# A change to a kernel

A Trainium2 kernel in raw Bass. Each change is traced through the code before it is run; then its result is given, and at the end why.

## The inputs

The reference program's inputs, by name, type and shape:

~~~text
x: float32 [4, 512, 256]
ctx_1024: float32 [4, 512, 256]
L0_xattn_Wq: float32 [256, 256]
L0_xattn_bq: float32 [256]
L0_xattn_Wk: float32 [256, 256]
L0_xattn_bk: float32 [256]
L0_xattn_Wv: float32 [256, 256]
L0_xattn_bv: float32 [256]
L0_xattn_Wo: float32 [256, 256]
L0_xattn_bo: float32 [256]
L0_ffn_norm_w: float32 [256]
L0_ffn_wq: float32 [256, 2048]
L0_ffn_keys: float32 [8, 64, 2, 128]
L0_ffn_expert_down: float32 [4096, 256]
L0_ffn_expert_up: float32 [4096, 256]
~~~

## The kernel

This version passes the check below. Parts that the changes do not touch are left out, as marked.

~~~python
import numpy as np
import concourse.bass as bass
from concourse import mybir
from contextlib import ExitStack
F32 = mybir.dt.float32
BF16 = mybir.dt.bfloat16
I32 = mybir.dt.int32
U32 = mybir.dt.uint32
ALU = mybir.AluOpType
ACT = mybir.ActivationFunctionType
AX = mybir.AxisListType
B, S, D = 4, 512, 256
NT = B * S
P = 128
KD = D // P
H, DK = 16, 16
HG = 4
NG = B * H // HG
TB = S // P
# ... lines 20 to 23 left out
MR = 2
EPS = 1e-5
FH, NK, TOPK = 8, 64, 16
NE = NK * NK
HP = FH * 2
JL = NE // P
TILES = NT // P
CH = 2
TC = CH * P
TK = 16
BPT = P // TK
PAIR = 2
# ... lines 36 to 39 left out
for _a, _n in enumerate(ROWS):
# ... lines 41 to 48 left out
        self.tensor, self.words, self.at = tensor, words, 0
    def take(self, words, dt=F32):
        a = self.at
        self.at += (words + 7) // 8 * 8
        assert self.at <= self.words, self.at
        v = self.tensor[:, a:a + words]
        return v if dt == F32 else v.bitcast(dt)
def build(nc, x, ctx_in, Wq, bq, Wk, bk, Wv, bv, Wo, bo, norm_w, wq, keys, down, up, out):
    ctx = ExitStack()
    with ctx:
        def sem(name):
            return ctx.enter_context(nc.semaphore(name))
# ... lines 61 to 67 left out
        mem = Arena(ctx.enter_context(nc.sbuf_tensor("mem", [P, WORDS], F32)), WORDS)
        psum = [ctx.enter_context(nc.psum_tensor(f"bank{i}", [P, 512], F32)) for i in range(8)]
# ... lines 70 to 88 left out
        wpos = mem.take(P)
        wres = mem.take(P)
        tok = mem.take(5 * P // 2, BF16).rearrange("p (c n) -> p c n", c=5)
# ... lines 92 to 98 stand in the diff
        cT = mem.take(KD * S).rearrange("p (k t) -> p k t", k=KD)
        proj = [mem.take(S) for _ in range(2)]
        rest = mem.take(S)
        part = [mem.take(3 * S // 2, BF16).rearrange("p (c t) -> p c t", c=3) for _ in range(2)]
        qst = [mem.take(HG * S // 2, BF16).rearrange("p (h t) -> p h t", h=HG) for _ in range(4)]
# ... lines 104 to 109 stand in the diff
        x1 = [mem.take(CH * D).rearrange("p (t d) -> p t d", t=CH) for _ in range(2)]
        y_sb = [mem.take(CH * D).rearrange("p (t d) -> p t d", t=CH) for _ in range(2)]
        rest_own = y_sb[0].rearrange("p t d -> p (t d)")
        xnT = [mem.take(KD * TC).rearrange("p (k t) -> p k t", k=KD) for _ in range(2)]
        w_sb = [mem.take(KD * D).rearrange("p (k n) -> p k n", k=KD) for _ in range(4)]
        Wq_sb, Wk_sb, Wv_sb, Wo_sb = w_sb
        bqk = mem.take(2 * KD).rearrange("p (w k) -> p w k", w=2)
        nw = mem.take(KD)
# ... lines 118 to 127 stand in the diff
        rstd = [mem.take(TB) for _ in range(2)]
        half = mem.take(TB)
        half_exp = mem.take(1)
# ... lines 131 to 145 stand in the diff
        oj = [mem.take(JL * TK // 2, BF16).rearrange("p (a c t) -> p a c t", a=TP, c=JL) for _ in range(2)]
# ... lines 147 to 157 stand in the diff
            n = n_tiles * len(TASKS)
            return [(first + t * (steps - first) // n, t // len(TASKS), *TASKS[t % len(TASKS)]) for t in range(n)]
# ... lines 160 to 166 stand in the diff
                  (0, "proj", (0, 1)), (0, "proj", (0, 2)), (0, "proj", (0, 3)), (0, "v", (0, 0)), (0, "v", (0, 1))]
        plan = []
        for g in range(SLOTS):
            b, r = g // HG, g % HG
# ... lines 171 to 185 left out
            if g % 2 == 0 and g >= choice_start(0):
# ... lines 187 to 189 left out
                if 1 <= tile <= NA:
                    ev.append((6, "tok", tile - 1))
            if g < JL // 2:
                ev.append((7, "down", g))
# ... lines 194 to 200 stand in the diff
            e = order[(name, index)]
            return e % 2, e // 2, psum[6 + e % 2]
        def wait_taken(eng, name, index):
            bank, n, _ = place(name, index)
            eng.wait_ge(misc_read[bank], n + 1)
        def wait_filled(eng, name, index):
            bank, n, ps = place(name, index)
            eng.wait_ge(misc_full[bank], n + 1)
            return ps, misc_read[bank]
# ... lines 210 to 230 left out
        pv_done = sem("pv_done")
        o_ev = sem("o_ev")
        nrm = sem("nrm")
        x_bo = sem("x_bo")
        e_stat = sem("e_stat")
        e_scale = sem("e_scale")
        e_fin = sem("e_fin")
        e_out = sem("e_out")
        x1_wr = [sem(f"x1_wr{i}") for i in range(2)]
        xn_wr = [sem(f"xn_wr{i}") for i in range(2)]
# ... lines 241 to 247 stand in the diff
        econst = sem("econst")
        iconst = sem("iconst")
        pcd = sem("pcd")
# ... lines 251 to 266 left out
        tok_wr = sem("tok_wr")
# ... lines 268 to 284 left out
        def parts_ready(eng, b, n):
            if b == 0 and n % 2:
                eng.wait_ge(split_own, 4 * (n // 2 + 1))
            else:
                eng.wait_ge(split, 4 * (pool_splits(b, n) + 1))
        def sim_filled(eng, tile):
            if isinstance(tile, int) and tile < NA:
                if tile >= 0:
                    wait_filled(eng, "sim", (tile, 1))
            else:
                eng.wait_ge(sim_mm, tile * 2 - (2 * NA - 2))
        def sim_taken(eng, tile):
            if isinstance(tile, int) and tile < NA:
                wait_taken(eng, "sim", (tile, 0))
                wait_taken(eng, "sim", (tile, 1))
            else:
                eng.wait_ge(sim_ev, tile * 2 - (2 * NA - 2))
        def tok_filled(eng, tile):
            if isinstance(tile, int) and tile < NA:
                if tile >= 0:
# ... lines 305 to 311 stand in the diff
            elif isinstance(c, int) and c < 16:
                if c >= 0:
                    eng.wait_ge(ow_rdy, c + 1 - sum(o < c for o in OWN))
            else:
                eng.wait_ge(ow_rdy, c + (1 - len(OWN)))
        def product_made(eng, k, q):
            if q % 2:
                eng.wait_ge(m_pool, k * 8 + (q // 2 + 1))
            else:
                eng.wait_ge(m_rdy, k * 8 + (q // 2 + 1))
        def at_least(eng, s, value):
            if isinstance(value, int) and value <= 0:
                return
            eng.wait_ge(s, value)
        class Steps:
# ... lines 327 to 332 left out
            def after(self, n):
                self.eng.wait_ge(self.s, n)
# ... lines 335 to 337 left out
            def restart(self):
                if self.n:
                    self.after(self.n)
                    self.eng.sem_clear(self.s)
# ... lines 342 to 361 stand in the diff
                par = (0 if kk0 is None else kk0) + sl
                now = {"tasks": [(t0 + t, kind, i) for s, t, kind, i in tasks if s == x],
                       "fetch": [t0 + (t + 1) for s, t, kind, i in tasks if s == x and (kind, i) == ("search", 4)],
                       "mult": [(t0 + (t + 1), x - s) for s, t, kind, i in tasks
                                if x - s in (0, 1) and (kind, i) == ("choose", 3)],
                       "sums": [(t0 + t, 2 * i // FH) for s, t, kind, i in tasks if s + 1 == x and kind == "search" and
# ... lines 368 to 374 stand in the diff
                now["turned"] = turned
                yield x % 16, k0 + sl, par % 2, kk, now
        def back(k, par, kk, q, lag):
# ... lines 378 to 387 left out
        def _(sp):
            def load_weight(n, src, done):
                sp.dma_start(w_sb[n], src.rearrange("(k p) n -> p k n", p=P)).then_inc(done, 16)
            def load_x(b):
                if b >= 3:
                    wait_taken(sp, "o", (b - 3, 1))
                sp.dma_start(x_sb[b % 3], x[b].rearrange("(t p) d -> p t d", p=P)).then_inc(x_ld[b % 3], 16)
# ... lines 395 to 401 left out
            def load_stacks(g):
# ... lines 403 to 405 left out
                if g >= 4:
                    sp.wait_ge(pv_done, 4 * (g - 3))
# ... lines 408 to 428 left out
            def store_half(b, e):
                n = 2 * b + e
                rows = slice(b * S + e * TC, b * S + (e + 1) * TC)
                sp.wait_ge(e_out, 2 * (n + 1))
                sp.dma_start(x1_d[rows, :].rearrange("(t p) d -> p t d", p=P), x1[e]).then_inc(x1_wr[e], 16)
                wait_taken(sp, "yT", (b, e))
                sp.dma_start(xn_d[:, :, rows], xnT[e]).then_inc(xn_wr[e], 16)
                if n == HBN - 1:
                    sp.dma_start(xn_d[:, :, NT:NT + P], xnT[e][:, :, TC - P:TC]).then_inc(xn_wr[e], 16)
            def load_sim_input(tile):
                if not isinstance(tile, int) or tile > 0:
                    sim_filled(sp, tile - 1)
                sp.dma_start(xs, xn_d[:, :, bass.ds(tile * P, P)]).then_inc(xs_ld, 16)
            def store_choice(tile):
                if isinstance(tile, int) and tile < NA:
                    wait_taken(sp, "tok", tile)
                else:
                    sp.wait_ge(tok_ev, tile - (NA - 1))
                sp.dma_start(tok_d[bass.ds(tile * P, P), :], tokS.rearrange("p b c t -> p (b c t)")).then_inc(tok_wr, 16)
# ... lines 448 to 458 left out
            sp.dma_start(bo_sb, bo.rearrange("(o n) -> o n", o=1).to_broadcast([P, D])).then_inc(o_ld, 16)
# ... lines 460 to 467 left out
            for g in range(SLOTS):
# ... lines 469 to 482 left out
                if g < JL // 2:
                    wait_taken(sp, "down", g)
                    sp.dma_start(downT_d[:, :, 2 * g:2 * g + 2, :], dT[g % 2]).then_inc(dT_wr[g % 2], 16)
                tile = (g + 1 - choice_start(0)) // 2
                if g == choice_start(tile) - 1 and 0 <= tile < NA:
                    for e in range(2):
                        sp.wait_ge(xn_wr[e], 16 * (tile // TB + 1))
# ... lines 490 to 503 stand in the diff
                    block_weighed(sp, (tile - 3) * BPT - 2)
# ... lines 505 to 521 stand in the diff
                          .then_inc(xr_ld, 16)
                    if q == 2 and on(kk, -1, 6):
                        at_least(sp, g_mm, k * 16)
                        sp.dma_start(xm[1 - par], xn_d[:, :, bass.ds((k + 1) * TC, TC)]).then_inc(xm_ld[1 - par], 16)
# ... lines 526 to 540 left out
        def _(pool):
# ... lines 542 to 544 left out
            nc.gpsimd.memset(place_of[:, 0:1], NK << LOW).then_inc(econst, 1)
# ... lines 546 to 548 left out
            nc.gpsimd.iota(pcode, pattern=[[0, FH], [1, NC]], base=8, channel_multiplier=0).then_inc(econst, 1)
# ... lines 550 to 583 left out
            def weight_parts(v):
                w, c = wpos, tok
                pool.wait_ge(dec_w, v + 1)
                tok_filled(pool, v - 1)
                steps.all()
                n = steps.count(nc.gpsimd.tensor_tensor(w, wf, one.to_broadcast([P, P]), ALU.mult))
                steps.after(n)
                n = steps.count(nc.gpsimd.tensor_scalar(w, w, 0.0, None, ALU.max))
                steps.after(n)
                n = steps.count(nc.gpsimd.tensor_copy(c[:, 2, :], w))
                steps.after(n)
                n = steps.count(nc.gpsimd.tensor_tensor(wres, w, c[:, 2, :], ALU.subtract))
                steps.after(n)
                n = steps.count(nc.gpsimd.tensor_copy(c[:, 3, :], wres))
                steps.after(n)
                nc.gpsimd.tensor_tensor(c[:, 4, :], wres, c[:, 3, :], ALU.subtract).then_inc(wsp, 1)
# ... lines 600 to 617 left out
            def second_scale(n):
                a, r, v1, v2, v3, s2 = chain
                base = 6 * n
                pool.wait_ge(e_stat, 4 * (n + 1))
                if n:
                    pool.wait_ge(e_out, 2 * n)
                nc.gpsimd.tensor_scalar(a, mve[:, :, 1], EPS, None, ALU.add).then_inc(e_scale, 1)
                pool.wait_ge(e_scale, base + 1)
                nc.gpsimd.tensor_tensor(r, a, half[:, 0:CH], ALU.pow).then_inc(e_scale, 1)
                pool.wait_ge(e_scale, base + 2)
                nc.gpsimd.tensor_tensor(v1, mve[:, :, 1], r, ALU.mult).then_inc(e_scale, 1)
                pool.wait_ge(e_scale, base + 3)
                nc.gpsimd.tensor_tensor(v2, v1, r, ALU.mult).then_inc(e_scale, 1)
                pool.wait_ge(e_scale, base + 4)
                nc.gpsimd.tensor_scalar(v3, v2, EPS, None, ALU.add).then_inc(e_scale, 1)
                pool.wait_ge(e_scale, base + 5)
                nc.gpsimd.tensor_tensor(v2, v3, half[:, 0:CH], ALU.pow).then_inc(e_scale, 1)
                pool.wait_ge(e_scale, base + 6)
                nc.gpsimd.tensor_tensor(s2, v2, r, ALU.mult).then_inc(e_fin, 1)
# ... lines 637 to 644 left out
            for i in range(4):
                pool.wait_ge(consts, 5 + i)
                nc.gpsimd.memset(kst[i][SK:SK + MR], 1.0).then_inc(consts, 1)
# ... lines 648 to 652 left out
            numbers = p_sb[2].rearrange("p h t -> p (h t)")[:, 0:P * PAIR].bitcast(I32).rearrange("p (c t) -> p c t", c=P)
            nc.gpsimd.iota(numbers, pattern=[[1, P], [0, PAIR]], base=0, channel_multiplier=0).then_inc(iconst, 1)
            pool.wait_ge(iconst, 1)
            nc.gpsimd.tensor_copy(iota, numbers).then_inc(iconst, 1)
            for g in range(SLOTS):
# ... lines 658 to 660 left out
                ends = g == choice_start(tile) + 1 and 0 <= tile < NA
# ... lines 662 to 671 left out
                        split_projection(b + 1, n)
                if r == 2 and b >= 1:
                    second_scale(2 * (b - 1))
# ... lines 675 to 685 stand in the diff
                i0, i1 = weighing(q, tokT[2 * (1 - par) + q // BPT])
                nc.gpsimd.tensor_tensor(ow[q % 2], i0, i1, ALU.mult).then_inc(ow_rdy, 1)
            def weigh_hidden(k, par, q):
# ... lines 689 to 691 left out
                nc.gpsimd.tensor_tensor(gm[q % 4], gm[q % 4], coef[par][:, 2 * q:2 * q + 2, :], ALU.mult)\
                  .then_inc(m_pool, 1)
            def run(*where):
# ... lines 695 to 700 stand in the diff
                    for tile, half in now["sums"]:
                        candidates(tile, half)
                    for tile in now["numbers"]:
                        expert_numbers(tile)
                    for tile, kind, i in now["tasks"]:
# ... lines 706 to 712 stand in the diff
            act.wait_ge(consts, 2)
            nc.scalar.activation(half_exp, ones[:, 0:1], ACT.Exp).then_inc(table, 1)
            def take(name, index):
# ... lines 716 to 718 left out
                if name in ("xT", "cT"):
# ... lines 720 to 722 left out
                    nc.scalar.copy(dst[:, :, e * TC:(e + 1) * TC], src).then_inc(done, 1)
# ... lines 724 to 731 left out
                elif name == "v":
                    b, e = index
                    if b >= 2:
                        act.wait_ge(pv_done, 16 * (b - 1))
# ... lines 736 to 741 left out
                elif name == "max":
                    if index >= 2:
                        act.wait_ge(mr_wr[index % 2], 16 * (index // 2))
                    nc.scalar.copy(mrow[index % 2][0:MR * HG, :], ps[0:MR * HG, 0:S // 2].bitcast(BF16)).then_inc(done, 1)
# ... lines 746 to 753 left out
                elif name == "yT":
# ... lines 755 to 757 left out
                    if b >= 1:
                        act.wait_ge(xn_wr[e], 16 * b)
# ... lines 760 to 763 left out
                elif name == "down":
                    src = ps[:, :].rearrange("p (k j e) -> p k j e", k=KD, j=2)
                    if index >= 2:
                        act.wait_ge(dT_wr[index % 2], 16 * (index // 2))
                    nc.scalar.copy(dT[index % 2], src).then_inc(done, 1)
                elif name == "sim":
                    tile, n = index
                    if tile and n == 0:
                        act.wait_ge(st1, FH * tile)
                    nc.scalar.copy(sim[:, n * 512:(n + 1) * 512], ps[:, :]).then_inc(done, 1)
                elif name == "tok":
                    if index:
                        act.wait_ge(tok_wr, 16 * index)
                    nc.scalar.copy(tokS, ps[:, 0:5 * P // 2].bitcast(BF16).rearrange("p (c b t) -> p b c t", c=5, b=BPT))\
                      .then_inc(done, 1)
                elif name == "wqT":
                    if index >= 1:
                        wait_taken(act, "wqk", index - 1)
                    nc.scalar.copy(wqT, ps[:, :].rearrange("p (c k f) -> p c k f", c=2, k=KD)).then_inc(done, 1)
                elif name == "kyT":
                    nc.scalar.copy(kyT, ps[:, 0:2 * NK].rearrange("p (c n) -> p c n", c=2)).then_inc(done, 1)
                elif name == "wqk":
                    src = ps[:, 0:KD * 2 * NK].rearrange("p (k n) -> p k n", k=KD)
                    nc.scalar.copy(wqk[:, :, index * 2 * NK:(index + 1) * 2 * NK], src).then_inc(done, 1)
                else:
                    raise ValueError(name)
            def probabilities(g, i):
# ... lines 791 to 793 left out
                if quad >= 3 and hh == 0:
                    act.wait_ge(pv_done, quad - 2)
                if quad == 2 and hh == 0:
# ... lines 797 to 819 stand in the diff
                    at_least(act, st1, tile * FH)
                nc.scalar.copy(sim[:, n * 512:(n + 1) * 512], psum[0][:, :]).then_inc(sim_ev, 1)
            def take_tok(tile):
                tok_filled(act, tile)
                act.wait_ge(tok_wr, tile * 16)
                nc.scalar.copy(tokS, psum[1][:, 0:5 * P // 2].bitcast(BF16).rearrange("p (c b t) -> p b c t", c=5, b=BPT))\
# ... lines 826 to 832 stand in the diff
                else:
                    nc.scalar.activation(bank, bank, ACT.Gelu).then_inc(g_act, 1)
            def take_coef(k, par, q):
# ... lines 836 to 839 left out
                src = psum[2 + q % 2][:, :].rearrange("p (t j) -> p j t", j=JL)
                nc.scalar.copy(coef[1 - par][:, :, q * TK:(q + 1) * TK], src).then_inc(c_ev, 1)
# ... lines 842 to 849 stand in the diff
                        gelu(k * 16 + q, q)
# ... lines 851 to 856 stand in the diff
                        take_tok(tile)
                    for tile, n in now["mult"]:
                        take_sim(tile, n)
            runs(act, run)
        @block.vector
        def _(dve):
# ... lines 863 to 880 left out
            def max_parts(g):
# ... lines 882 to 887 left out
                nc.vector.tensor_tensor(mres, n, m[:, :, 0, :], ALU.subtract).then_inc(mp_done, 1)
                dve.wait_ge(mp_done, 3 * g + 2)
                nc.vector.tensor_copy(m[:, :, 1, :], mres).then_inc(mp_done, 1)
            def normalise(g):
                ps, done = wait_filled(dve, "oT", g)
                if g >= 4 and g % 4 == 0:
                    wait_filled(dve, "aT", (g // 4 - 1, 1))
                v = ps[:, :].rearrange("p (t h c) -> p t h c", t=TB, h=HG)
                if g:
                    wait_taken(dve, "oT", g - 1)
                nc.vector.reciprocal(rden, v[:, :, :, DK]).then_inc(nrm, 1)
                dve.wait_ge(nrm, g + 1)
                r = g % HG
                o = attn[:, :, r * HG * DK:(r + 1) * HG * DK].rearrange("p t (h c) -> p t h c", h=HG)
                nc.vector.tensor_tensor(o, v[:, :, :, 0:DK], rden.unsqueeze(3).to_broadcast([P, TB, HG, DK]), ALU.mult)\
                  .then_inc(done, 1)
            def residual(b, e):
                n = 2 * b + e
                ps, done = wait_filled(dve, "o", (b, e))
                dve.wait_ge(x_bo, b + 1)
                if b:
                    dve.wait_ge(x1_wr[e], 16 * b)
                nc.vector.tensor_tensor(x1[e], ps[:, :].rearrange("p (t d) -> p t d", t=CH),
                                        x_sb[b % 3][:, e * CH:(e + 1) * CH, :], ALU.add).then_inc(done, 1)
                wait_taken(dve, "o", (b, e))
                for t in range(CH):
                    nc.vector.bn_stats(st6e[:, t, :], x1[e][:, t, :]).then_inc(e_stat, 1)
                if n:
                    dve.wait_ge(e_fin, n)
                for t in range(CH):
                    dve.wait_ge(e_stat, 4 * n + t + 1)
                    nc.vector.bn_aggr(mve[:, t, :], st6e[:, t, :]).then_inc(e_stat, 1)
            def second_norm(b, e):
                n = 2 * b + e
                if n == 0:
                    dve.wait_ge(split_own, 8)
                dve.wait_ge(e_fin, n + 1)
                dve.wait_ge(e_stat, 4 * (n + 1))
                if b:
                    wait_filled(dve, "yT", (b - 1, e))
                for t in range(CH):
                    nc.vector.tensor_scalar(y_sb[e][:, t, :], x1[e][:, t, :], mve[:, t, 0:1], chain[5][:, t:t + 1],
                                            ALU.subtract, ALU.mult).then_inc(e_out, 1)
# ... lines 931 to 1011 left out
            def choose_experts(tile, kind, i):
                if kind == "search":
                    search(tile, i)
                elif kind == "candidates":
                    return
                elif kind == "choose":
                    choose(tile, i)
                elif kind == "keys":
                    make_keys(tile)
                else:
                    extract(i)
                    if i == 3:
                        decode(tile)
# ... lines 1025 to 1040 left out
            for g in range(SLOTS):
                b, r = g // HG, g % HG
                for i in range(16):
# ... lines 1044 to 1058 left out
                    if r == 2 and b >= 1 and i in (13, 15):
                        second_norm(b - 1, (i - 13) // 2)
                    for tile, kind, n in choice.get((g, i), []):
# ... lines 1062 to 1074 stand in the diff
                    dve.wait_ge(tokT_ld[r], ((k + 1) * 2 + q // BPT) * 4 + (16 - 4 * r))
                at_least(dve, c_mm, c - 1)
                block_weighed(dve, c - 2)
# ... lines 1078 to 1088 left out
                    nc.vector.tensor_tensor(ow[q % 2], i0, i1, ALU.mult).then_inc(ow_own, 1)
            def weigh_hidden(k, par, q):
                dve.wait_ge(g_act, k * 16 + (q + 1))
# ... lines 1092 to 1098 stand in the diff
                dve.wait_ge(xr_ld, k * 16)
                nc.vector.tensor_tensor(xr, psum[1][:, :].rearrange("p (t d) -> p t d", t=CH), xr, ALU.add)\
                  .then_inc(fin_add, 1)
            def run(*where):
                for q, k, par, kk, now in walk(*where):
# ... lines 1104 to 1109 stand in the diff
                        choose_experts(*task)
# ... lines 1111 to 1117 stand in the diff
            def mm(o, l, r, first=True, last=True):
                return nc.tensor.matmul(o, l, r, start=first, stop=last)
            def turn(o, i, ident):
                return nc.tensor.transpose(o, i, ident)
            def event(name, index):
                bank, n, ps = place(name, index)
                if n:
                    pe.wait_ge(misc_read[bank], n)
                if name in ("xT", "cT"):
# ... lines 1127 to 1132 left out
                    for k in range(KD):
                        for t in range(CH):
                            last = turn(ps[:, k * TC + t * P:k * TC + (t + 1) * P],
                                        src[:, e * CH + t, k * P:(k + 1) * P], identf)
                elif name == "proj":
# ... lines 1138 to 1143 left out
                    for k in range(KD):
                        last = mm(ps[:, :], w[:, k, n4 // 2 * P:(n4 // 2 + 1) * P], src[:, k, :], k == 0, k == KD - 1)
                elif name == "v":
# ... lines 1147 to 1150 left out
                    for t in range(CH):
                        o = ps[:, t * D:(t + 1) * D]
                        for k in range(KD):
                            last = mm(o, cT[:, k, (e * CH + t) * P:(e * CH + t + 1) * P], Wv_sb[:, k, :], k == 0, k == KD - 1)
                elif name == "max":
# ... lines 1156 to 1158 left out
                    for t in range(TB):
                        last = turn(psb[0:MR * HG, t * P:(t + 1) * P], mpart[g % 2][:, t].rearrange("p c h -> p (c h)"), identb)
                elif name == "oT":
                    g = index
                    pe.wait_ge(o_ev, g + 1)
                    for t in range(TB):
                        last = turn(ps[:, t * P:(t + 1) * P], oT[g % 2][:, t * P:(t + 1) * P], identf)
                elif name == "aT":
# ... lines 1167 to 1169 left out
                    for k in range(KD):
                        for t in range(CH):
                            last = turn(ps[:, k * TC + t * P:k * TC + (t + 1) * P],
# ... lines 1173 to 1206 left out
                elif name == "wqk":
                    wait_taken(pe, "wqT", index)
                    wait_taken(pe, "kyT", index)
                    for k in range(KD):
                        for c in range(2):
                            last = mm(ps[:, (k * 2 + c) * NK:(k * 2 + c + 1) * NK], wqT[:, c, k, :], kyT[:, c, :])
                elif name == "sim":
# ... lines 1214 to 1218 left out
                    for k in range(KD):
                        last = mm(ps[:, :], xs[:, k, :], wqk[:, k, n * 512:(n + 1) * 512], k == 0, k == KD - 1)
                elif name == "tok":
# ... lines 1222 to 1224 left out
                    for c in range(5):
                        last = turn(psb[:, c * P:(c + 1) * P], tok[:, c, :], identb)
                last.then_inc(misc_full[bank], 1)
            def scores(g, i):
# ... lines 1229 to 1234 left out
                mm(psum[n % 3][:, :], qst[g % 4][0:SK, hh, t * P:(t + 1) * P], kst[g % 4][0:SK, hh, :]).then_inc(s_full, 1)
# ... lines 1236 to 1244 left out
            def values(quad):
                g, t = quad // TB, quad % TB
                b, r = g // HG, g % HG
                pe.wait_ge(p_ready, 4 * (quad + 1))
                if t == 0:
                    if g:
                        pe.wait_ge(o_ev, g)
                    wait_taken(pe, "v", (b, 0))
                    wait_taken(pe, "v", (b, 1))
                for hh in range(HG):
                    last = mm(psum[5][32 * hh:32 * hh + 32, :], v_sb[b % 2][:, t, r * HG + hh, :], p_sb[quad % 3][:, hh, :],
                              t == 0, t == TB - 1)
                last.then_inc(pv_done, 1)
# ... lines 1258 to 1261 left out
            for g in range(SLOTS):
                for i in range(16):
# ... lines 1264 to 1266 left out
                        turned_scores(g - 2, i)
                    if g < NG:
                        scores(g, i)
# ... lines 1270 to 1278 stand in the diff
                at_least(pe, sim_ev, tile * 2 + (n - 2 * NA))
                for k in range(KD):
                    last = mm(psum[0][:, :], xs[:, k, :], wqk[:, k, n * 512:(n + 1) * 512], k == 0, k == KD - 1)
                last.then_inc(sim_mm, 1)
            def turn_numbers(tile, k, q):
# ... lines 1284 to 1288 left out
                for c in range(5):
                    last = turn(psb[:, c * P:(c + 1) * P], tok[:, c, :], identb)
                last.then_inc(tok_mm, 1)
            def coefficients(k, q):
# ... lines 1293 to 1296 left out
                for t in range(TK):
                    for w in range(3):
                        a, e = t // PAIR, t % PAIR
                        last = mm(psum[2 + q % 2][:, t * JL:(t + 1) * JL], oh[q % 2][:, a, :, e], ow[q % 2][:, w, a, :, e],
                                  w == 0, w == 2)
                last.then_inc(c_mm, 1)
# ... lines 1303 to 1308 stand in the diff
                    at_least(pe, g_act, k * 16 + (q - 1))
                else:
# ... lines 1311 to 1317 stand in the diff
                if kk == 0 and q % 4 == 0:
                    pe.wait_ge(up_ld[q // 4], 16)
# ... lines 1320 to 1322 left out
                for j in range(2):
                    for c in range(KD):
                        last = mm(psum[6][:, c * TC:(c + 1) * TC], up_sb[:, 2 * q + j, c * P:(c + 1) * P], gm[q % 4][:, j, :],
                                  q == 0 and j == 0 and c == 0, q == 15 and j == 1 and c == KD - 1)
                last.then_inc(o_mm, 1)
            def turn_output(k, turned):
                pe.wait_ge(ot_ev, k)
                at_least(pe, tok_ev, turned - (NA - 1))
                at_least(pe, fin_add, k - 1)
                for t in range(CH):
# ... lines 1333 to 1340 stand in the diff
                        hidden(k, kk, par, q)
# ... lines 1342 to 1347 stand in the diff
                    for tile in now["turn"]:
                        turn_numbers(tile, k, q)
                    if q == 3 and on(kk, 1, 8):
                        turn_output(k, now["turned"])
                    for tile, n in now["mult"]:
                        similarities(tile, n)
# ... lines 1354 to 1357 left out
def kernel(**inputs):
# ... lines 1359 to 1362 left out
    for name in _INS:
        a = np.ascontiguousarray(inputs[name])
        arrays[f"in_{name}"] = a
        args.append(nc.dram_tensor(f"in_{name}", a.shape, mybir.dt.from_np(a.dtype), kind="ExternalInput").ap())
# ... lines 1367 to 1370 left out
~~~

## The check

Each version is built for the chip and then run in the instruction-level simulator with its race detector on. The run must end, and the outputs must be finite and agree with the reference within bounds. A version can fail by a data race, a semaphore race, a deadlock, NaN or inf, wrong values, a read of memory that it has not written, or a refusal by the build. The simulator fills memory that was never written with NaN and refuses most reads of bytes that still belong to an earlier tile. The race detector takes semaphore waits and drains, with what follows from them, as order. Queue order serves between TensorE's matmuls and transposes, except in the row-tile case below; on another engine it does not order a compute instruction's write after an earlier compute instruction's read, whatever the distance. It also counts as data races, when nothing orders them, two engines on one PSUM bank and 32-partition quadrant, reads included; two matmuls from different row tiles of one tiling mode into one bank and quadrant; and two Pool instructions in which different Q7 cores both read or both write the same 16 partitions, the cores being counted from each operand's start partition. A wait on an engine's compute instruction covers its earlier compute instructions. Most reads of SBUF or PSUM bytes last written under another tensor's name are refused, padding included.

## Change 1, to the kernel above

~~~diff
--- before.py
+++ after.py
@@ -92,7 +92,6 @@
         tokS = mem.take(5 * P // 2, BF16).rearrange("p (b c t) -> p b c t", b=BPT, c=5)
         iota = mem.take(P * PAIR // 2, BF16).rearrange("p (c t) -> p c t", c=P)
         mark = mem.at
-        x_sb = [mem.take(TB * D).rearrange("p (t d) -> p t d", t=TB) for _ in range(3)]
         c_sb = [mem.take(TB * D).rearrange("p (t d) -> p t d", t=TB) for _ in range(2)]
         xn_sb = mem.take(TB * D).rearrange("p (t d) -> p t d", t=TB)
         xT = mem.take(KD * S).rearrange("p (k t) -> p k t", k=KD)
@@ -104,6 +103,18 @@
         kst = [mem.take(HG * S // 2, BF16).rearrange("p (h t) -> p h t", h=HG) for _ in range(4)]
         v_sb = [mem.take(TB * H * 32).rearrange("p (t h c) -> p t h c", t=TB, h=H) for _ in range(2)]
         p_sb = [mem.take(HG * S).rearrange("p (h t) -> p h t", h=HG) for _ in range(3)]
+        nmx = [mem.take(TB * HG).rearrange("p (t h) -> p t h", t=TB) for _ in range(2)]
+        mres = mem.take(TB * HG).rearrange("p (t h) -> p t h", t=TB)
+        mpart = [mem.take(TB * MR * HG // 2, BF16).rearrange("p (t c h) -> p t c h", t=TB, c=MR) for _ in range(2)]
+        mrow = [mem.take(S // 2, BF16) for _ in range(2)]
+        dn_sb = [mem.take(2 * D).rearrange("p (j d) -> p j d", j=2) for _ in range(2)]
+        dT = [mem.take(KD * 2 * P).rearrange("p (k j e) -> p k j e", k=KD, j=2) for _ in range(2)]
+        wq_sb = [mem.take(KD * 2 * P).rearrange("p (k n) -> p k n", k=KD) for _ in range(2)]
+        ky_sb = [mem.take(2 * P).rearrange("p (c d) -> p c d", c=2) for _ in range(2)]
+        wqT = mem.take(2 * KD * P).rearrange("p (c k f) -> p c k f", c=2, k=KD)
+        kyT = mem.take(2 * NK).rearrange("p (c n) -> p c n", c=2)
+        tail = mem.at
+        x_sb = [mem.take(TB * D).rearrange("p (t d) -> p t d", t=TB) for _ in range(3)]
         oT = [mem.take(S) for _ in range(2)]
         attn = mem.take(TB * D).rearrange("p (t d) -> p t d", t=TB)
         aT = mem.take(KD * S).rearrange("p (k t) -> p k t", k=KD)
@@ -118,10 +129,6 @@
         bvT = mem.take(KD)
         bo_sb = mem.take(D)
         ones = mem.take(P)
-        nmx = [mem.take(TB * HG).rearrange("p (t h) -> p t h", t=TB) for _ in range(2)]
-        mres = mem.take(TB * HG).rearrange("p (t h) -> p t h", t=TB)
-        mpart = [mem.take(TB * MR * HG // 2, BF16).rearrange("p (t c h) -> p t c h", t=TB, c=MR) for _ in range(2)]
-        mrow = [mem.take(S // 2, BF16) for _ in range(2)]
         rden = mem.take(TB * HG).rearrange("p (t h) -> p t h", t=TB)
         st6 = mem.take(TB * 6).rearrange("p (t c) -> p t c", t=TB)
         mv = mem.take(TB * 2).rearrange("p (t c) -> p t c", t=TB)
@@ -131,15 +138,8 @@
         st6e = mem.take(CH * 6).rearrange("p (t c) -> p t c", t=CH)
         mve = mem.take(CH * 2).rearrange("p (t c) -> p t c", t=CH)
         chain = [mem.take(CH) for _ in range(6)]
-        dn_sb = [mem.take(2 * D).rearrange("p (j d) -> p j d", j=2) for _ in range(2)]
-        dT = [mem.take(KD * 2 * P).rearrange("p (k j e) -> p k j e", k=KD, j=2) for _ in range(2)]
-        wq_sb = [mem.take(KD * 2 * P).rearrange("p (k n) -> p k n", k=KD) for _ in range(2)]
-        ky_sb = [mem.take(2 * P).rearrange("p (c d) -> p c d", c=2) for _ in range(2)]
-        wqT = mem.take(2 * KD * P).rearrange("p (c k f) -> p c k f", c=2, k=KD)
-        kyT = mem.take(2 * NK).rearrange("p (c n) -> p c n", c=2)
         mem.at = mark
-        downT = mem.take(KD * JL * P).rearrange("p (k j e) -> p k j e", k=KD, j=JL)
-        up_sb = mem.take(JL * D).rearrange("p (j d) -> p j d", j=JL)
+        tokT = [mem.take(5 * P // 2, BF16).rearrange("p (b c t) -> p b c t", b=BPT, c=5) for _ in range(4)]
         coef = [mem.take(JL * TC).rearrange("p (j t) -> p j t", j=JL) for _ in range(2)]
         xm = [mem.take(KD * TC).rearrange("p (k t) -> p k t", k=KD) for _ in range(2)]
         oh = [mem.take(P * TK // 2, BF16).rearrange("p (a c t) -> p a c t", a=TP, c=P) for _ in range(2)]
@@ -147,11 +147,14 @@
         ow = [mem.take(3 * JL * TK // 2, BF16).rearrange("p (w a c t) -> p w a c t", w=3, a=TP, c=JL)
               for _ in range(2)]
         gm = [mem.take(2 * TC).rearrange("p (j t) -> p j t", j=2) for _ in range(4)]
-        tokT = [mem.take(5 * P // 2, BF16).rearrange("p (b c t) -> p b c t", b=BPT, c=5) for _ in range(4)]
+        assert mem.at <= tail
+        downT = mem.take(KD * JL * P).rearrange("p (k j e) -> p k j e", k=KD, j=JL)
+        up_sb = mem.take(JL * D).rearrange("p (j d) -> p j d", j=JL)
         outT = mem.take(KD * TC).rearrange("p (k t) -> p k t", k=KD)
         xr = mem.take(CH * D).rearrange("p (t d) -> p t d", t=CH)
-        SLOTS = NG + 5
-        NA = 6
+        SLOTS = NG + 2
+        NA = 5
+        LAST = NA - 1
         TASKS = ([("search", h) for h in range(FH)] +  [("choose", s) for s in range(4)] +
                  [("keys", 0)] + [("extract", s) for s in range(4)])
         def spread(n_tiles, first, steps):
@@ -160,7 +163,9 @@
         def choice_start(tile):
             return 2 * HG + 2 * tile
         choice = {}
-        for _t in range(NA):
+        for _n in range(FH):
+            choice.setdefault((choice_start(LAST) + (4 + 7 * _n // 2) // 16, (4 + 7 * _n // 2) % 16), []).append((LAST, *TASKS[_n]))
+        for _t in range(LAST):
             for _s, _, _kind, _i in spread(1, 5, 32):
                 choice.setdefault((choice_start(_t) + _s // 16, _s % 16), []).append((_t, _kind, _i))
         before = [(0, "xT", (0, 0)), (0, "xT", (0, 1)), (0, "cT", (0, 0)), (0, "cT", (0, 1)), (0, "proj", (0, 0)),
@@ -194,7 +199,10 @@
             if g < HP // 2:
                 ev += [(9, "wqT", g), (10, "kyT", g), (15, "wqk", g)]
             plan.append(sorted(ev, key=lambda e: e[0]))
-        order = {(n, i): e for e, (_, n, i) in enumerate(before + [e for s in plan for e in s])}
+        END = [(0, "oT", NG - 1), (0, "aT", (B - 1, 0)), (0, "aT", (B - 1, 1)), (0, "o", (B - 1, 0)), (0, "o", (B - 1, 1)),
+               (4, "yT", (B - 1, 0)), (5, "yT", (B - 1, 1)), (13, "tok", LAST)]
+        SIM_AT = (2, 4)
+        order = {(n, i): e for e, (_, n, i) in enumerate(before + [e for s in plan for e in s] + END)}
         misc_full = [sem("misc_full0"), sem("misc_full1")]
         misc_read = [sem("misc_read0"), sem("misc_read1")]
         def place(name, index):
@@ -241,7 +249,6 @@
         dT_wr = [sem(f"dT_wr{i}") for i in range(2)]
         dn_ld = [sem(f"dn_ld{i}") for i in range(2)]
         wq_ld = [sem(f"wq_ld{i}") for i in range(2)]
-        phase = sem("phase")
         HBN = 8
         dt_ld = [sem(f"dt_ld{i}") for i in range(4)]
         up_ld = [sem(f"up_ld{i}") for i in range(4)]
@@ -305,7 +312,7 @@
                     wait_filled(eng, "tok", tile)
             else:
                 eng.wait_ge(tok_mm, tile - (NA - 1))
-        OWN = [q for q in range(16) if q % 3 != 0]
+        OWN = [q for q in range(16) if q % 3 == 2]
         def block_weighed(eng, c):
             if isinstance(c, int) and c in OWN:
                 eng.wait_ge(ow_own, OWN.index(c) + 1)
@@ -342,20 +349,19 @@
                     self.n = 0
         def runs(eng, run):
             run(-1, 3, NA, 4, -1)
-            with eng.Fori(0, 2) as i:
-                run(i * 2 + 2, 2, i * 3 + (NA + 4), 3, None)
+            run(2, 4, NA + 4, TILES - NA - 4, 2)
             run(6, 1, TILES, 0, 6)
             run(7, 1, TILES, 0, 7)
             run(8, 1, TILES, 0, 8)
         def on(k, lo, hi):
             return k is None or lo <= k <= hi
-        FEW = 5
+        FEW = 3
         def walk(k0, n_slots, t0, n_tiles, kk0):
             tasks = spread(n_tiles, 0, 16 * n_slots)
             if kk0 == -1:
-                tasks = [(16 * n // FEW if n < FEW else 16 + 32 * (n - FEW) // (len(tasks) - FEW), *tasks[n][1:])
+                tasks = [(11 + 5 * n // FEW if n < FEW else 16 + 32 * (n - FEW) // (len(tasks) - FEW), *tasks[n][1:])
                          for n in range(len(tasks))]
-            turned = t0 - 2 if kk0 in (None, 6) else t0 - 1
+            turned = t0 - 2 if kk0 in (2, 6) else t0 - 1
             for x in range(16 * n_slots):
                 sl = x // 16
                 kk = None if kk0 is None else kk0 + sl
@@ -368,7 +374,7 @@
                                 2 * (i + 1) % FH == 0],
                        "numbers": [t0 + t for s, t, kind, i in tasks if s + 1 == x and (kind, i) == ("choose", 0)],
                        "turn": [t0 + t for s, t, kind, i in tasks if s + 3 == x and (kind, i) == ("extract", 3)]}
-                if x == 2 and kk0 in (None, 6):
+                if x == 2 and kk0 in (2, 6):
                     now["turn"].insert(0, t0 - 1)
                 if now["turn"]:
                     turned = now["turn"][-1]
@@ -490,14 +496,6 @@
                     load_sim_input(tile)
                 if g == choice_start(tile) and 1 <= tile <= NA:
                     store_choice(tile - 1)
-            for s in (*x1_wr, xn_wr[0]):
-                sp.wait_ge(s, 16 * B)
-            sp.wait_ge(xn_wr[1], 16 * (B + 1))
-            for s in dT_wr:
-                sp.wait_ge(s, 16 * (JL // 4))
-            sp.wait_ge(tok_wr, 16 * NA)
-            sp.sem_inc(phase, 1)
-            sp.wait_ge(phase, 5)
             def load_choice(tile, r):
                 if isinstance(tile, int):
                     block_weighed(sp, (tile - 3) * BPT - 1)
@@ -505,17 +503,41 @@
                     at_least(sp, oh_rdy, (tile - 3) * BPT * 2)
                 sp.wait_ge(tok_wr, (tile + 1) * 16)
                 sp.dma_start(tokT[r].rearrange("p b c t -> p (b c t)"), tok_d[bass.ds(tile * P, P), :]).then_inc(tokT_ld[r], 16)
-            load_choice(0, 0)
-            load_sim_input(NA)
-            load_choice(1, 1)
             JQ = JL // 4
-            for i in range(4):
+            def load_down(i):
                 sp.dma_start(downT[:, :, i * JQ:(i + 1) * JQ, :], downT_d[:, :, i * JQ:(i + 1) * JQ, :]).then_inc(dt_ld[i], 16)
-            for i in range(4):
+            def load_up(i):
                 src = up.rearrange("(p j) d -> p j d", j=JL)[:, i * JQ:(i + 1) * JQ, :]
                 sp.dma_start(up_sb[:, i * JQ:(i + 1) * JQ, :], src).then_inc(up_ld[i], 16)
+            for d in dT_wr:
+                sp.wait_ge(d, 16 * (JL // 4))
+            sp.wait_ge(pv_done, 4 * NG)
+            load_choice(0, 0)
+            load_choice(1, 1)
+            load_sim_input(NA)
+            load_down(0)
+            load_down(1)
+            def end(q):
+                if q == 4:
+                    store_half(B - 1, 0)
+                    store_half(B - 1, 1)
+                if q == 5:
+                    for d in x1_wr:
+                        sp.wait_ge(d, 16 * B)
+                    sp.wait_ge(xn_wr[0], 16 * B)
+                    sp.wait_ge(xn_wr[1], 16 * (B + 1))
+                    load_up(0)
+                    load_down(2)
+                    load_up(1)
+                    load_down(3)
+                    load_up(2)
+                    load_up(3)
+                if q == 13:
+                    store_choice(LAST)
             def run(*where):
                 for q, k, par, kk, now in walk(*where):
+                    if kk == -1:
+                        end(q)
                     if q == 0 and on(kk, 1, 8):
                         at_least(sp, out_wr, (k - 1) * 16)
                         sp.dma_start(xr, x1_d[bass.ds((k - 1) * TC, TC), :].rearrange("(t p) d -> p t d", p=P))\
@@ -675,11 +697,13 @@
                     second_scale(2 * (b - 1) + 1)
                 if r == 3 and b < B:
                     shift_x(b)
-                if ends:
+                if ends and tile != LAST:
                     weight_parts(tile)
-            pool.wait_ge(e_fin, 2 * B)
-            pool.sem_inc(phase, 1)
-            pool.wait_ge(phase, 5)
+            def end(q):
+                if q in (0, 1):
+                    second_scale(2 * (B - 1) + q)
+                if q == 9:
+                    weight_parts(LAST)
             def weigh(c, par, q):
                 pool.wait_ge(oh_rdy, c * 2 + 1)
                 at_least(pool, c_mm, c - 1)
@@ -695,6 +719,8 @@
                 for q, k, par, kk, now in walk(*where):
                     if on(kk, -1, 6) and not (kk == -1 and q in OWN):
                         weigh((k + 1) * 16 + q, par, q)
+                    if kk == -1:
+                        end(q)
                     k1, p1, kk1, q1 = back(k, par, kk, q, 1)
                     if on(kk1, 0, 7) and q1 % 2:
                         weigh_hidden(k1, p1, q1)
@@ -706,7 +732,6 @@
                         if (kind, i) == ("extract", 3):
                             weight_parts(tile)
                 steps.restart()
-            steps.restart()
             runs(pool, run)
         @block.scalar
         def _(act):
@@ -797,23 +822,23 @@
                     act.wait_ge(iconst, 2)
                 nc.scalar.activation(p_sb[quad % 3][:, hh, :], psum[3 + n % 2][:, :], ACT.Exp, scale=DK ** -0.5)\
                   .then_inc(p_ready, 1)
+            def take_average(g):
+                act.wait_ge(pv_done, 4 * (g + 1))
+                if g >= 2:
+                    bank, n, _ = place("oT", g - 2)
+                    act.wait_ge(misc_full[bank], n + 1)
+                nc.scalar.copy(oT[g % 2], psum[5][:, :]).then_inc(o_ev, 1)
             for _, name, index in before:
                 take(name, index)
             for g in range(SLOTS):
                 for i in range(16):
                     if 2 <= g < NG + 2:
                         probabilities(g - 2, i)
-                    if i == 2 and 3 <= g < NG + 3:
-                        act.wait_ge(pv_done, 4 * (g - 2))
-                        if g >= 5:
-                            bank, n, _ = place("oT", g - 5)
-                            act.wait_ge(misc_full[bank], n + 1)
-                        nc.scalar.copy(oT[(g - 3) % 2], psum[5][:, :]).then_inc(o_ev, 1)
+                    if i == 2 and g >= 3:
+                        take_average(g - 3)
                     for _, name, index in [e for e in plan[g] if e[0] == i]:
                         take(name, index)
-            wait_taken(act, "yT", (B - 1, 1))
-            act.sem_inc(phase, 1)
-            act.wait_ge(phase, 5)
+            take_average(NG - 1)
             def take_sim(tile, n):
                 act.wait_ge(sim_mm, tile * 2 - (2 * NA - 1 - n))
                 if n == 0:
@@ -826,7 +851,7 @@
                   .then_inc(tok_ev, 1)
             def gelu(g, q):
                 act.wait_ge(g_mm, g + 1)
-                bank = psum[4 + q % 2][:, :]
+                bank = psum[4 + 3 * (q % 2)][:, :]
                 if q % 2:
                     at_least(act, o_mm, g - 3)
                     nc.scalar.activation(gm[q % 4], bank.rearrange("p (j t) -> p j t", j=2), ACT.Gelu).then_inc(g_act, 1)
@@ -842,8 +867,11 @@
             def take_out(k):
                 act.wait_ge(o_mm, k * 16)
                 nc.scalar.copy(outT, psum[6][:, :].rearrange("p (k t) -> p k t", k=KD)).then_inc(ot_ev, 1)
-            take_sim(NA, 0)
-            take_sim(NA, 1)
+            def end(q):
+                for _, name, index in [e for e in END if e[0] == q]:
+                    take(name, index)
+                if q - 1 in SIM_AT:
+                    take_sim(NA, SIM_AT.index(q - 1))
             def run(*where):
                 for q, k, par, kk, now in walk(*where):
                     if on(kk, 0, 7):
@@ -851,6 +879,8 @@
                     k1, p1, kk1, q1 = back(k, par, kk, q, 1)
                     if on(kk1, -1, 6):
                         take_coef(k1, p1, q1)
+                    if kk == -1:
+                        end(q)
                     if q == 2 and on(kk, 1, 8):
                         take_out(k)
                     for tile in now["turn"]:
@@ -1062,13 +1092,19 @@
                         if (kind, n) == ("search", 0):
                             steps.restart()
                         choose_experts(tile, kind, n)
-            dve.wait_ge(e_out, 4 * B)
-            dve.sem_inc(phase, 1)
-            dve.wait_ge(phase, 5)
+            normalise(NG - 1)
+            def end(q):
+                if q in (2, 3):
+                    second_norm(B - 1, q - 2)
+                if q in (1, 2):
+                    residual(B - 1, q - 1)
+                if 1 <= q <= len(TASKS) - FH:
+                    choose_experts(LAST, *TASKS[FH + q - 1])
             dve.wait_ge(iconst, 2)
-            nc.vector.tensor_copy(psum[7][:, 0:P], iota.rearrange("p c t -> p (c t)").bitcast(F32)).then_inc(iconst, 1)
+            dve.wait_ge(o_ev, NG)
+            nc.vector.tensor_copy(psum[5][:, 0:P], iota.rearrange("p c t -> p (c t)").bitcast(F32)).then_inc(iconst, 1)
             dve.wait_ge(iconst, 3)
-            numbers = psum[7][:, 0:P].bitcast(BF16).rearrange("p (c t) -> p c t", c=P)
+            numbers = psum[5][:, 0:P].bitcast(BF16).rearrange("p (c t) -> p c t", c=P)
             def one_hots(k, par, kk, q):
                 c, r = (k + 1) * 16 + q, 2 * (1 - par) + q // BPT
                 if q % BPT == 0:
@@ -1092,7 +1128,7 @@
                 if q == 0:
                     dve.wait_ge(c_ev, (k + 1) * 16)
                 at_least(dve, o_mm, k * 16 + (q - 3))
-                nc.vector.tensor_tensor(gm[q % 4], psum[4 + q % 2][:, :].rearrange("p (j t) -> p j t", j=2),
+                nc.vector.tensor_tensor(gm[q % 4], psum[4 + 3 * (q % 2)][:, :].rearrange("p (j t) -> p j t", j=2),
                                         coef[par][:, 2 * q:2 * q + 2, :], ALU.mult).then_inc(m_rdy, 1)
             def add_residual(k):
                 dve.wait_ge(fin_mm, k)
@@ -1104,6 +1140,8 @@
                     k1, p1, kk1, q1 = back(k, par, kk, q, 1)
                     if on(kk, -1, 6):
                         one_hots(k, par, kk, q)
+                    if kk == -1:
+                        end(q)
                     if on(kk1, 0, 7) and q1 % 2 == 0:
                         weigh_hidden(k1, p1, q1)
                     for task in now["tasks"]:
@@ -1111,7 +1149,6 @@
                     if q == 4 and on(kk, 1, 8):
                         add_residual(k)
                 steps.restart()
-            steps.restart()
             runs(dve, run)
         @block.tensor
         def _(pe):
@@ -1270,9 +1307,7 @@
                     quad = 4 * (g - 2) + i // 4 - 1
                     if i % 4 == 1 and 0 <= quad < 4 * NG:
                         values(quad)
-            wait_filled(pe, "yT", (B - 1, 1))
-            pe.sem_inc(phase, 1)
-            pe.wait_ge(phase, 5)
+            values(4 * NG - 1)
             def similarities(tile, n):
                 if n == 0:
                     pe.wait_ge(xs_ld, tile * 16 + 16)
@@ -1303,6 +1338,9 @@
             def hidden(k, kk, par, q):
                 if kk == 0 and q % 4 == 0:
                     pe.wait_ge(dt_ld[q // 4], 16)
+                if kk == 0 and q == 0:
+                    wait_taken(pe, "yT", (B - 1, 1))
+                    wait_taken(pe, "tok", LAST)
                 if q == 0:
                     pe.wait_ge(xm_ld[par], (k - par) * 8 + 16)
                 if q % 2:
@@ -1311,7 +1349,7 @@
                     at_least(pe, m_rdy, k * 8 + q // 2)
                 for j in range(2):
                     for c in range(KD):
-                        last = mm(psum[4 + q % 2][:, j * TC:(j + 1) * TC], downT[:, c, 2 * q + j, :], xm[par][:, c, :],
+                        last = mm(psum[4 + 3 * (q % 2)][:, j * TC:(j + 1) * TC], downT[:, c, 2 * q + j, :], xm[par][:, c, :],
                                   c == 0, c == KD - 1)
                 last.then_inc(g_mm, 1)
             def output(k, kk, q):
@@ -1333,8 +1371,11 @@
                     for c in range(KD):
                         last = turn(psum[1][:, t * D + c * P:t * D + (c + 1) * P], outT[:, c, t * P:(t + 1) * P], identf)
                 last.then_inc(fin_mm, 1)
-            similarities(NA, 0)
-            similarities(NA, 1)
+            def end(q):
+                for _, name, index in [e for e in END if e[0] == q]:
+                    event(name, index)
+                if q in SIM_AT:
+                    similarities(NA, SIM_AT.index(q))
             def run(*where):
                 for q, k, par, kk, now in walk(*where):
                     if on(kk, 0, 7):
@@ -1342,6 +1383,8 @@
                     k1, p1, kk1, q1 = back(k, par, kk, q, 1)
                     if on(kk1, -1, 6):
                         coefficients(k1, q1)
+                    if kk == -1:
+                        end(q)
                     k2, p2, kk2, q2 = back(k, par, kk, q, 2)
                     if on(kk2, 0, 7):
                         output(k2, kk2, q2)
~~~

### Trace

1. The hunks in order.
- x_sb moves behind a new `tail`; nmx to kyT move in front of it.
- The second layout becomes tokT, coef, xm, oh, oj, ow, gm, then `assert mem.at <= tail`, then downT and up_sb.
- SLOTS goes 21 to 18, NA 6 to 5, LAST=4; LAST's searches get their own steps.
- END events join `order`.
- `phase` goes. OWN shrinks to 2,5,8,11,14. Fori becomes `run(2, 4, NA + 4, TILES - NA - 4, 2)`. FEW becomes 3.
- SP, Pool, ACT, DVE and PE each get an `end(q)` run inside slot kk=-1.
- Hidden banks go from 4,5 to 4,7. The number table moves from psum[7] to psum[5].
- Two `steps.restart()` before the runs go.

2. Addresses, in words after mark. First layout: c_sb 0, xn_sb 2048, xT 3072, cT 4096, proj 5120, rest 6144, part 6656, qst 8192, kst 12288, v_sb 16384, p_sb 20480 to 26624, nmx/mres/mpart to 26704, mrow to 27216, dn_sb to 28240, dT to 29264, wq_sb to 30288, ky_sb to 30800, wqT to 31312, kyT to 31440 = tail. Then x_sb to 34512, oT 35536, attn 36560, aT 37584, x1 38608, y_sb 39632, xnT 40656, w_sb to 42704. Second: tokT 0, coef 1280, xm 17664, oh 18688, oj 20736, ow 21248, gm 22784 to 24832. The assert holds. downT runs to 33024, up_sb to 41216, outT to 41728, xr to 42240, below w_sb's end, so no space is added.

3. Can the new tokT, xm or oh land on data still in use, now that the barrier is gone? SP has `sp.wait_ge(pv_done, 4 * NG)` before load_choice(0, 0). Value 64 is the last `values` matmul, after all p_sb, v_sb, qst and kst reads, and after the PE reads of c_sb and cT earlier on that engine. DVE has `dve.wait_ge(o_ev, NG)`; take_average(15) waits pv_done 64 first. Pool writes ow after `pool.wait_ge(oh_rdy, c * 2 + 1)`, and ACT writes coef in the order of c_mm, both downstream. Closed.

4. downT has two k planes. Chunks 0 and 1 take 24832–26880 and 28928–30976: p_sb, the max buffers, dT, wq_sb, ky_sb, wqT. The dT stores are awaited at 16*8=128 each. The rest was consumed by PE before pv_done 64. Chunks 2 and 3 reach x_sb (31440 on), and up_sb covers x_sb through xnT, Wq and the first words of Wk. These are issued in end(5), after store_half(3, 0/1) (e_out 14, 16 and yT taken), x1_wr 64 and xn_wr 64/80. e_out 16 follows both residuals, so x_sb is free; yT taken follows the y_sb, aT, attn and oT reads on PE; xn_wr frees xnT. The 80 matches the extra store of n == HBN - 1 = 7. xr touches Wo only at kk=1. No gap there.

5. Does the shortened loop drop a product? PE in slot 17, i=13 gives quad 4*15+3-1=62; `values(4 * NG - 1)` adds 63, with p_ready 256 from slots 2..17. ACT averages 0..14 in slots 3..17, then take_average(15). values(60) needs o_ev 15, produced at ACT slot 17, i=2. END carries oT 15, aT, o and yT of batch 3, and tok 4. The plan lines for oT to yT are left out; the r==2 code printed places batch 3 at g=18, outside the new loop.

6. The new slot as a possible deadlock. DVE normalise(15) waits oT 15, which PE issues in end(0) after o_ev 16. PE then runs aT and o; ACT takes aT in its end(0). DVE runs one_hots 0 and 1 (c_mm thresholds -1 and 0 are skipped), then end(1): residual(3,0), choose 0 of LAST. Even if Pool's expert-number code in the loop waits for choose 0 (lines left out), DVE reaches it without Pool's weigh. Pool then weighs 0, and second_scale(6) needs e_stat 28, given at DVE q=1.

7. Step q=2: DVE one_hots 2 needs c_mm 1, from PE step 1. second_norm(3,0) needs e_fin 7, from Pool end(0). residual(3,1) follows, giving e_stat 32. Pool weighs 1 before second_scale(7), which needs e_stat 32 and e_out 14; second_norm(3,0) precedes residual(3,1), so both come. q=3: second_norm(3,1) with e_fin 8. PE yT at 4 and 5 then have e_out 14 and 16. No cycle.

8. LAST: tasks FH+q-1 for q=1..9 end with extract 3 and decode at q=9; Pool weight_parts(4) at q=9, PE tok at 13, ACT take, SP store_choice(4). tok_wr reaches 80, which tile 5's take_tok needs. Tile 5's searches start at 11, 12, 14, after LAST.

9. Tile 5 similarity: SP loads xs after sim (4,1) is filled; PE n=0 at q=2 with sim_ev threshold 0; ACT at q=3 waits sim_mm 10-9=1 and st1 40, reached because LAST's searches are at steps 4..28 of slots 16–17. PE n=1 at q=4 waits sim_ev 1; ACT at q=5 waits sim_mm 2. Counts agree.

10. PSUM. Bank 5: the DVE write waits o_ev 16, after ACT's last read of it, and no later printed line uses bank 5 elsewhere; it writes F32, which the Trainium skill's PSUM page requires for VectorE (4-byte elements). Bank 7: could hidden q=1 meet an END event there? hidden(0) first waits yT(3,1) and tok LAST taken; being adjacent in `order`, they cover both misc banks. Bank 4's last exp is behind p_ready 256. gelu, weigh_hidden and hidden all use 4 + 3*(q%2), so they agree.

11. OWN: block 16 on ow_rdy needs 16+1-5=12, and Pool made 11 in the first sixteen; right. load_choice(4) waits blocks 7 and 6 on Pool, and oh_rdy 16 covers DVE's own block 5, earlier on that engine. For tile 5, blocks 15 (Pool) and 14 (ow_own 5) agree.

12. run(2,4,9,7,2): 119 tasks in 64 steps. Tile 9 ends near 9, for step 24; tile 13 near 45, before slot 5 (48). Tile 15 extracts at 63; its turn falls to x==2 of run 6. Tile 8 likewise turns at x==2 of run 2, where turned becomes 8 and tok_ev 4 is met by tiles 5..8. The restart at a run's end still waits before clearing; without the earlier one the count merely carries on, since thresholds come from `self.n`. The Steps body is left out in part.

13. Weighing: no fault was found in the printed lines. The riskiest new access is up_sb and the later downT chunks over live x_sb, x1 and xnT, closed by end(5)'s x1_wr and xn_wr waits behind store_half. What remains open is the left-out Pool and plan lines, where a deadlock or race could hide. The forecast is a pass.

Verdict before the run: it passes the check (chance of passing: 81 in 100).

### Result

The version passed the check. It also gave the right result on a Trainium2 chip.

## Why change 1 passed

A near version failed with a data race:

~~~text
RaceCondition: Single-core race (core 0)
READ(mem) without proper synchronization with prior op WRITE(mem) which is DVE instruction #1234, but this READ is only synchronized with DVE instructions through #1233.
Prior Instruction I-6140 : DVE BNStatsAggregate wait:S[e_stat]>=29 out=[dt.float32@mem_set+52368:[[53200, 128], [1, 2]]] in=[dt.float32@mem_set+52352:[[53200, 128], [1, 6]]]  update:S[e_stat]++1
[cut]
~~~

From that version to this one:

~~~diff
--- before.py
+++ after.py
@@ -1095,8 +1095,8 @@
             normalise(NG - 1)
             def end(q):
+                if q in (2, 3):
+                    second_norm(B - 1, q - 2)
                 if q in (1, 2):
                     residual(B - 1, q - 1)
-                if q in (2, 3):
-                    second_norm(B - 1, q - 2)
                 if 1 <= q <= len(TASKS) - FH:
                     choose_experts(LAST, *TASKS[FH + q - 1])
~~~

The easiest place to break is the single statistics buffer `mve`, which the last batch's two halves now share inside DVE's `end`. `residual(3, 0)` at q=1 brings `e_stat` to 28. At q=2, `second_norm(3, 0)` must read `mve[:, t, 0:1]` before `residual(3, 1)` refills it, and the printed order does that.

The later overwrite is ordered too. `bn_aggr` of n=7 first waits for `e_stat` 29, which the first `bn_stats` of n=7 gives. That instruction follows `second_norm` on DVE, and by the check's rule a wait on an engine's compute instruction covers its earlier compute instructions.

The near version swaps the two calls. The message's prior write, `BNStatsAggregate wait:S[e_stat]>=29`, is n=7, t=0, since 4*7+0+1 is 29. The unsynchronised read is likely `second_norm(3, 0)`; the cut message does not name it. It waits only for `e_stat` 28, the level of n=6, so no wait covers the newer write. Its data would also belong to the other half (values not run).

The deciding rule comes from the check and the message. The Trainium skill's VectorE page states for the chip that two consecutive DVE instructions do not make a read after a write safe; but one intervening DVE op removed the stale read it measured, and here the `bn_aggr` of t=1 stands between, so the page does not show that the chip would fail.

The trace in hindsight. The forecast was right. Step 7 holds the deciding order, "second_norm(3,0) precedes residual(3,1)", but uses it only against a deadlock. No step tests who overwrites `mve`, so the nearest failure was passed by.

Step 4 is false in "The rest was consumed by PE": `mres`, inside chunks 0 and 1's span 24832–26880, is read by DVE's `tensor_copy(m[:, :, 1, :], mres)`, and `mrow` by a transfer counted on `mr_wr`.

The other numbers recount correctly. Steps 5, 6 and 12 name lines that are left out. The result settles the open doubt of step 13: no deadlock or race in those lines under the check.

To carry over. When a change moves the last trips of a loop into a new schedule, check for each single-buffered intermediate that its reader for one half is issued before the next half's writer, and that the writer is ordered after that read, by a wait on it or on a later compute instruction of its engine, or by an explicit drain.
